# A change to a kernel

A Trainium2 kernel in Tile for eight cores. Each change is traced through the code before it is run; then its result is given, and at the end why.

## The inputs

From the reference program:

~~~python
kernel_name = 'mk_conv_preact_d2_conv_nchw512_33f758'
~~~

The reference program's inputs, by name, type and shape, before any split over the cores:

~~~text
x: bfloat16 [16, 512, 64, 64]
L0_conv_W: bfloat16 [512, 537]
L0_conv_bias: bfloat16 [512]
L1_conv_w1: bfloat16 [32, 512]
L1_conv_b1: bfloat16 [32]
L1_conv_w2: bfloat16 [512, 32]
L1_conv_b2: bfloat16 [512]
~~~

## The kernel

This version passes the check below.

~~~python
import numpy as np
import ml_dtypes
from concourse import mybir
from concourse.libnrt import get_dma_mask_from_physical, logical_to_physical_core_id
from concourse.libnrt import PhysicalAddress
from contextlib import ExitStack
import concourse.bass as bass
BF = mybir.dt.bfloat16
F32 = mybir.dt.float32
ET = mybir.EngineType
OP = mybir.AluOpType
AF = mybir.ActivationFunctionType
NEG = -3.0e38
Q = 1024
def input_shard_spec():
    return {"x": (("core_a", "core_b", "hbm"), None, None, None)}
def selectors():
    sel = np.zeros((128, 32 * 25 + 103), np.float32)
    for pr in range(2):
        for pc in range(16):
            for di in range(5):
                for dj in range(5):
                    sel[(pr + di) * 20 + pc + dj, (pr * 16 + pc) * 25 + di * 5 + dj] = 1.0
    return sel
def kernel(tc, ins, outs):
    nc = tc.nc
    x, out = ins["x"], outs[0]
    W, bias = ins["L0_conv_W"], ins["L0_conv_bias"]
    w1, b1, w2, b2 = ins["L1_conv_w1"], ins["L1_conv_b1"], ins["L1_conv_w2"], ins["L1_conv_b2"]
    xv = x.rearrange("b (c p) h w -> b c p (h w)", p=128)
    ov = out.rearrange("b (c p) h w -> b c p (h w)", p=128)
    oall = out.rearrange("(s b) (c p) h w -> b c p s (h w)", b=2, p=128)
    sel_h = nc.inline_tensor(selectors().astype(ml_dtypes.bfloat16))
    id_np = np.eye(128, dtype=np.float32)
    id_h = nc.inline_tensor(id_np.astype(ml_dtypes.bfloat16))
    grp_np = np.kron(np.eye(8, dtype=np.float32), np.full((16, 16), 1.0 / 16, np.float32))
    grp_h = nc.inline_tensor(grp_np)
    io_h = nc.inline_tensor(np.broadcast_to(np.arange(7, dtype=np.float32), (128, 4, 7)).copy())
    ones_np = np.zeros((128, 128), np.float32)
    ones_np[:25] = 1.0
    ones_h = nc.inline_tensor(ones_np.astype(ml_dtypes.bfloat16))
    with ExitStack() as es:
        cst = es.enter_context(tc.sbuf_pool(name="cst", bufs=1))
        big = es.enter_context(tc.sbuf_pool(name="big", bufs=1))
        xp = es.enter_context(tc.sbuf_pool(name="xp", bufs=7))
        wk = es.enter_context(tc.sbuf_pool(name="wk", bufs=2))
        sm = es.enter_context(tc.sbuf_pool(name="sm", bufs=2))
        dr = es.enter_context(tc.tile_pool(name="dr", bufs=8, space=bass.MemoryType.DRAM))
        psA = es.enter_context(tc.psum_pool(name="psA", bufs=4))
        psB = es.enter_context(tc.psum_pool(name="psB", bufs=4))
        fes = ExitStack()
        fx = fes.enter_context(tc.sbuf_pool(name="fx", bufs=1))
        fw = fes.enter_context(tc.sbuf_pool(name="fw", bufs=2))
        def ps(shape=(128, 512), dt=F32):
            return psA.tile(list(shape), dt, name="ps", tag="ps")
        def psb(shape=(128, 512)):
            return psB.tile(list(shape), F32, name="cb", tag="cb")
        xt = {}
        def load_x(b, cs=range(4)):
            for c in cs:
                t = xp.tile([128, 4096], BF, name="xt", tag="xt")
                eng = nc.sync if c % 2 == 0 or b else nc.scalar
                eng.dma_start(out=t[:], in_=xv[b, c])
                xt[b, c] = t
        nc.scalar.preload_act_table_set("natural_log_exp_and_others")
        load_x(0)
        ident = cst.tile([128, 128], BF, name="ident")
        nc.sync.dma_start(out=ident[:], in_=id_h[:])
        grp = cst.tile([128, 128], F32, name="grp")
        nc.sync.dma_start(out=grp[:], in_=grp_h[:])
        sel = fx.tile([128, 903], BF, name="sel")
        nc.sync.dma_start(out=sel[:], in_=sel_h[:])
        kio = cst.tile([128, 4, 7], F32, name="kio")
        nc.scalar.dma_start(out=kio[:], in_=io_h[:])
        small = cst.tile([128, 8], BF, name="small")
        nc.gpsimd.dma_start(out=small[:, 0:4], in_=bias.rearrange("(c p) -> p c", p=128))
        nc.gpsimd.dma_start(out=small[:, 4:8], in_=b2.rearrange("(c p) -> p c", p=128))
        b1r = cst.tile([32, 1], BF, name="b1r")
        nc.gpsimd.dma_start(out=b1r[:], in_=b1.rearrange("(e o) -> e o", o=1))
        bb = cst.tile([128, 8], F32, name="bb")
        nc.vector.tensor_copy(out=bb[:], in_=small[:])
        b1f = cst.tile([32, 1], F32, name="b1f")
        nc.vector.tensor_copy(out=b1f[:], in_=b1r[:])
        eps6 = cst.tile([128, 1], F32, name="eps6")
        nc.vector.memset(eps6[:], 1e-6)
        eps5 = cst.tile([128, 1], F32, name="eps5")
        nc.vector.memset(eps5[:], 1e-5)
        ones = cst.tile([128, 128], BF, name="ones")
        nc.sync.dma_start(out=ones[:], in_=ones_h[:])
        gt = fx.tile([128, 21760 + 16], BF, name="gt")
        nc.gpsimd.memset(gt[:, 21760:21776], 0.0)
        gf = gt[:, 0:21760]
        g = gf.rearrange("p (c C r w) -> p c C r w", c=4, C=4, r=68)
        nc.gpsimd.memset(g[:, :, :, 0:2, :], 0.0)
        nc.gpsimd.memset(g[:, :, :, 66:68, :], 0.0)
        nc.gpsimd.memset(g[:, :, 0, 2:66, 0:2], 0.0)
        nc.gpsimd.memset(g[:, :, 3, 2:66, 18:20], 0.0)
        P = []
        for k in range(1, 7):
            p_t = big.tile([128, 64, 66], BF, name=f"P{k}")
            nc.gpsimd.memset(p_t[:, :, 0:1], NEG)
            nc.gpsimd.memset(p_t[:, :, 65:66], NEG)
            P.append(p_t)
        HA = big.tile([128, 66, 64], BF, name="HA")
        nc.gpsimd.memset(HA[:, 0:1, :], NEG)
        nc.gpsimd.memset(HA[:, 65:66, :], NEG)
        HB = big.tile([128, 65, 64], BF, name="HB")
        nc.gpsimd.memset(HB[:, 0:1, :], NEG)
        nc.gpsimd.memset(HB[:, 64:65, :], NEG)
        wraw = HB[:].rearrange("p a b -> p (a b)")[:, 64:64 + 2148].rearrange("p (o c) -> p o c", o=4)
        nc.scalar.dma_start(out=wraw, in_=W.rearrange("(o p) c -> p o c", p=128))
        HAf = HA[:].rearrange("p a b -> p (a b)")
        w1r = HAf[0:32, 64:576]
        nc.gpsimd.dma_start(out=w1r, in_=w1[:, :])
        w2r = HAf[:, 1024:1152].rearrange("p (c e) -> p c e", c=4)
        nc.gpsimd.dma_start(out=w2r, in_=w2.rearrange("(c p) e -> p c e", p=128))
        gsn = fx.tile([128, 64, 64], BF, name="gsn")
        WT = fx.tile([128, 4, 512], BF, name="WT")
        W25 = fx.tile([128, 512], BF, name="W25")
        nc.vector.memset(W25[:], 0.0)
        w1T = cst.tile([128, 4, 32], F32, name="w1T")
        w2T = cst.tile([32, 512], F32, name="w2T")
        for k in range(4):
            pt = ps((128, 512), BF)
            for o in range(4):
                nc.tensor.transpose(pt[:, o * 128:(o + 1) * 128], wraw[:, o, k * 128:(k + 1) * 128], ident[:])
            nc.scalar.copy(out=WT[:, k, :], in_=pt[:])
        pt = ps((128, 512), BF)
        for o in range(4):
            nc.tensor.transpose(pt[0:25, o * 128:(o + 1) * 128], wraw[:, o, 512:537], ident[:])
        nc.scalar.copy(out=W25[0:25, :], in_=pt[0:25, :])
        pt = ps((128, 512), BF)
        for k in range(4):
            nc.tensor.transpose(pt[:, k * 32:(k + 1) * 32], w1r[:, k * 128:(k + 1) * 128], ident[0:32, 0:32])
        nc.scalar.copy(out=w1T[:], in_=pt[:, 0:128].rearrange("p (k e) -> p k e", k=4))
        pt = ps((128, 512), BF)
        for k in range(4):
            nc.tensor.transpose(pt[0:32, k * 128:(k + 1) * 128], w2r[:, k, :], ident[:])
        nc.scalar.copy(out=w2T[:], in_=pt[0:32, :])
        def group_stats(me, tag):
            pg = ps((128, 8))
            nc.tensor.matmul(pg[:], lhsT=grp[:], rhs=me[:].rearrange("p c t -> p (c t)"), start=True, stop=True)
            gm = sm.tile([128, 4, 2], F32, name="gm" + tag)
            nc.vector.tensor_copy(out=gm[:], in_=pg[:].rearrange("p (c t) -> p c t", t=2))
            r = sm.tile([128, 4], F32, name="r" + tag)
            nc.vector.tensor_tensor(out=r[:], in0=gm[:, :, 0], in1=gm[:, :, 0], op=OP.mult)
            nc.vector.tensor_tensor(out=r[:], in0=gm[:, :, 1], in1=r[:], op=OP.subtract)
            nc.scalar.activation(out=r[:], in_=r[:], func=AF.Ln, bias=eps5[:])
            nc.scalar.activation(out=r[:], in_=r[:], func=AF.Exp, scale=-0.5)
            return gm, r
        mes = {}
        def stats(b, cs=range(4)):
            if b not in mes:
                mes[b] = sm.tile([128, 4, 2], F32, name="me")
            me = mes[b]
            for c in cs:
                if b == 0 and c < 3:
                    st = sm.tile([128, 8, 6], F32, name="st")
                    for i in range(8):
                        nc.vector.bn_stats(out=st[:, i, :], in_=xt[b, c][:, i * 512:(i + 1) * 512])
                    nc.vector.bn_aggr(out=me[:, c, :], in_=st[:].rearrange("p a b -> p (a b)"))
                    sq1 = sm.tile([128, 1], F32, name="sq1")
                    nc.vector.tensor_tensor(out=sq1[:], in0=me[:, c, 0:1], in1=me[:, c, 0:1], op=OP.mult)
                    nc.vector.tensor_tensor(out=me[:, c, 1:2], in0=me[:, c, 1:2], in1=sq1[:], op=OP.add)
                else:
                    ac = sm.tile([128, 2, 4], F32, name="ac")
                    for i in range(4):
                        jk = fw.tile([128, 1024], BF, name="v")
                        nc.scalar.activation(out=jk[:], in_=xt[b, c][:, i * 1024:(i + 1) * 1024], func=AF.Copy, accum_out=ac[:, 0, i:i + 1])
                        jk = fw.tile([128, 1024], BF, name="v")
                        nc.scalar.activation(out=jk[:], in_=xt[b, c][:, i * 1024:(i + 1) * 1024], func=AF.Square, accum_out=ac[:, 1, i:i + 1])
                    nc.vector.tensor_reduce(out=me[:, c, :], in_=ac[:], op=OP.add, axis=mybir.AxisListType.X)
                    nc.vector.tensor_scalar(out=me[:, c, :], in0=me[:, c, :], scalar1=1.0 / 4096, scalar2=None, op0=OP.mult)
        def front(b):
            me = mes[b]
            gm, r = group_stats(me, "a")
            nb = sm.tile([128, 4], F32, name="nb")
            nc.vector.scalar_tensor_tensor(out=nb[:], in0=gm[:, :, 0], scalar=-1.0, in1=r[:], op0=OP.mult, op1=OP.mult)
            for c in range(4):
                x3 = xt[b, c][:].rearrange("p (h w) -> p h w", h=64)
                for C in range(4):
                    lo, hi = max(0, 16 * C - 2), min(64, 16 * C + 18)
                    o0 = lo - (16 * C - 2)
                    if b == 1 or c == 3:
                        nc.scalar.activation(out=g[:, c, C, 2:66, o0:o0 + hi - lo], in_=x3[:, :, lo:hi], func=AF.Identity,
                                             bias=nb[:, c:c + 1], scale=r[:, c:c + 1])
                        continue
                    nc.vector.tensor_scalar(out=g[:, c, C, 2:66, o0:o0 + hi - lo], in0=x3[:, :, lo:hi],
                                            scalar1=gm[:, c, 0:1], scalar2=r[:, c:c + 1], op0=OP.subtract, op1=OP.mult)
            gview = gsn[:].rearrange("p (R pr) (C pc) -> p pr pc R C", pr=2, pc=16)
            for h in range(2):
                T = fw.tile([128, 64, 32], BF, name="T")
                for j in range(4):
                    pt = psb() if b == 0 else ps()
                    for i in range(16):
                        R, C = h * 16 + j * 4 + i // 4, i % 4
                        for c in range(4):
                            nc.tensor.matmul(pt[:, i * 32:(i + 1) * 32], lhsT=gt[:, ((c * 4 + C) * 68 + 2 * R) * 20:((c * 4 + C) * 68 + 2 * R) * 20 + 128],
                                             rhs=g[:, c, C, 2 * R + 2:2 * R + 4, 2:18], start=(c == 0), stop=(c == 3))
                    nc.scalar.copy(out=T[:, j * 16:(j + 1) * 16, :], in_=pt[:].rearrange("p (a b) -> p a b", a=16))
                for j in range(4):
                    ph = psA.tile([128, 8, 64], F32, name="ph", tag="ps")
                    for i in range(8):
                        nc.tensor.matmul(ph[:, i, :], lhsT=sel[:, (j * 8 + i) * 25:(j * 8 + i) * 25 + 128], rhs=T[:, :, j * 8 + i], start=True, stop=True)
                    sq = fw.tile([128, 512], BF, name="sq", bufs=1)
                    nc.scalar.activation(out=sq[:], in_=ph[:].rearrange("p a b -> p (a b)"), func=AF.Square)
                    pn = ps()
                    nc.tensor.matmul(pn[:], lhsT=ones[:], rhs=sq[:], start=True, stop=True)
                    nrm = fw.tile([128, 512], F32, name="nrm")
                    nc.scalar.activation(out=pn[:], in_=pn[:], func=AF.Ln, bias=eps6[:])
                    nc.scalar.activation(out=nrm[:], in_=pn[:], func=AF.Exp, scale=-0.5)
                    nc.vector.tensor_tensor(out=gview[:, j // 2, 8 * (j % 2):8 * (j % 2) + 8, 16 * h:16 * h + 16, :],
                                            in0=ph[:].rearrange("p a (R C) -> p a R C", R=16),
                                            in1=nrm[:].rearrange("p (a R C) -> p a R C", a=8, R=16), op=OP.mult)
            me2 = sm.tile([128, 4, 2], F32, name="me2")
            for o in range(4):
                osl = slice(o * 128, (o + 1) * 128)
                a1 = sm.tile([128, 8], F32, name="a1")
                a2 = sm.tile([128, 4], F32, name="a2")
                y = xt[b, o]
                for t2 in range(4):
                    v = fw.tile([128, 1024], BF, name="v")
                    for tt in range(2):
                        t = t2 * 2 + tt
                        pm = ps()
                        for k in range(4):
                            nc.tensor.matmul(pm[:], lhsT=WT[:, k, osl], rhs=g[:, k, :, 2 + 8 * t:10 + 8 * t, 2:18].rearrange("p C r c -> p r C c"), start=(k == 0), stop=False)
                        nc.tensor.matmul(pm[:], lhsT=W25[:, osl], rhs=gsn[:, 8 * t:8 * t + 8, :], start=False, stop=True)
                        nc.scalar.activation(out=v[:, tt * 512:(tt + 1) * 512], in_=pm[:], func=AF.Relu, bias=bb[:, o:o + 1], accum_out=a1[:, t:t + 1])
                    ysl = y[:, t2 * 1024:(t2 + 1) * 1024]
                    nc.vector.tensor_tensor(out=ysl, in0=ysl, in1=v[:], op=OP.add)
                    nc.scalar.activation(out=v[:], in_=ysl, func=AF.Square, accum_out=a2[:, t2:t2 + 1])
                nc.vector.tensor_reduce(out=me2[:, o, 0:1], in_=a1[:], op=OP.add, axis=mybir.AxisListType.X)
                nc.vector.tensor_reduce(out=me2[:, o, 1:2], in_=a2[:], op=OP.add, axis=mybir.AxisListType.X)
            nc.vector.tensor_scalar(out=me2[:], in0=me2[:], scalar1=1.0 / 4096, scalar2=None, op0=OP.mult)
            nc.vector.tensor_tensor(out=me2[:, :, 0], in0=me2[:, :, 0], in1=me[:, :, 0], op=OP.add)
            gm2, r2 = group_stats(me2, "b")
            gap = sm.tile([128, 4], F32, name="gap")
            nc.vector.tensor_tensor(out=gap[:], in0=me2[:, :, 0], in1=gm2[:, :, 0], op=OP.subtract)
            nc.vector.tensor_tensor(out=gap[:], in0=gap[:], in1=r2[:], op=OP.mult)
            ph1 = ps((32, 1))
            for c in range(4):
                nc.tensor.matmul(ph1[:], lhsT=w1T[:, c, :], rhs=gap[:, c:c + 1], start=(c == 0), stop=(c == 3))
            hm = sm.tile([32, 1], F32, name="hm")
            nc.scalar.activation(out=hm[:], in_=ph1[:], func=AF.Relu, bias=b1f[:])
            ph2 = ps((128, 4))
            for c in range(4):
                nc.tensor.matmul(ph2[:, c:c + 1], lhsT=w2T[:, c * 128:(c + 1) * 128], rhs=hm[:], start=True, stop=True)
            s = sm.tile([128, 4], F32, name="s")
            nc.vector.tensor_tensor(out=s[:], in0=ph2[:], in1=bb[:, 4:8], op=OP.add)
            nc.vector.tensor_scalar(out=s[:], in0=s[:], scalar1=0.0, scalar2=None, op0=OP.max)
            qf = sm.tile([128, 4], F32, name="qf")
            ge = sm.tile([128, 4, 5], F32, name="ge")
            nc.vector.tensor_tensor(out=ge[:], in0=s[:].rearrange("p (c o) -> p c o", o=1).broadcast_to([128, 4, 5]), in1=kio[:, :, 1:6], op=OP.is_ge)
            nc.vector.tensor_reduce(out=qf[:], in_=ge[:], op=OP.add, axis=mybir.AxisListType.X)
            q1 = sm.tile([128, 4], F32, name="q1")
            nc.vector.tensor_scalar(out=q1[:], in0=qf[:], scalar1=1.0, scalar2=None, op0=OP.add)
            fb = sm.tile([128, 4], F32, name="fb")
            fs = sm.tile([128, 4], F32, name="fs")
            nc.vector.tensor_tensor(out=fb[:], in0=s[:], in1=qf[:], op=OP.subtract)
            nc.vector.tensor_tensor(out=fb[:], in0=fb[:], in1=r2[:], op=OP.mult)
            nc.vector.tensor_tensor(out=fs[:], in0=q1[:], in1=s[:], op=OP.subtract)
            nc.vector.tensor_tensor(out=fs[:], in0=fs[:], in1=r2[:], op=OP.mult)
            e1 = sm.tile([128, 4, 7], F32, name="e1")
            e2 = sm.tile([128, 4, 7], F32, name="e2")
            def bc(a):
                return a[:].rearrange("p (c o) -> p c o", o=1).broadcast_to([128, 4, 7])
            nc.vector.tensor_tensor(out=e1[:], in0=kio[:], in1=bc(qf), op=OP.is_equal)
            nc.vector.tensor_tensor(out=e1[:], in0=e1[:], in1=bc(fs), op=OP.mult)
            nc.vector.tensor_tensor(out=e2[:], in0=kio[:], in1=bc(q1), op=OP.is_equal)
            nc.vector.tensor_tensor(out=e2[:], in0=e2[:], in1=bc(fb), op=OP.mult)
            nc.vector.tensor_tensor(out=e1[:], in0=e1[:], in1=e2[:], op=OP.add)
            nc.vector.tensor_scalar(out=fb[:], in0=r2[:], scalar1=1.0, scalar2=None, op0=OP.add)
            nc.vector.tensor_tensor(out=e1[:, :, 0], in0=e1[:, :, 0], in1=fb[:], op=OP.add)
            cc_ = sm.tile([128, 4], F32, name="cc_")
            nc.vector.tensor_tensor(out=cc_[:], in0=gm2[:, :, 0], in1=r2[:], op=OP.mult)
            nc.vector.tensor_scalar(out=cc_[:], in0=cc_[:], scalar1=-2.0, scalar2=None, op0=OP.mult)
            return e1, cc_
        def pools(b, c, coef, cc_):
            y = xt[b, c]
            y3 = y[:].rearrange("p (h w) -> p h w", h=64)
            tt = nc.vector.tensor_tensor
            MX = OP.max
            M = HB[:, 1:64, :].rearrange("p a b -> p (a b)").rearrange("p (h w) -> p h w", h=64)
            tt(out=M, in0=y3[:, :, 0:63], in1=y3[:, :, 1:64], op=MX)
            tt(out=HA[:, 1:65, 1:63], in0=M[:, :, 0:62], in1=M[:, :, 1:63], op=MX)
            nc.vector.tensor_copy(out=HA[:, 1:65, 0:64:63], in_=M[:, :, 0:63:62])
            tt(out=HB[:, 1:64, :], in0=HA[:, 1:64, :], in1=HA[:, 2:65, :], op=MX)
            tt(out=P[0][:, :, 1:65], in0=HB[:, 0:64, :], in1=HB[:, 1:65, :], op=MX)
            for k in range(1, 6):
                tt(out=HA[:, 1:65, :], in0=P[k - 1][:, :, 0:64], in1=P[k - 1][:, :, 2:66], op=MX)
                tt(out=P[k][:, :, 1:65], in0=HA[:, 0:64, :], in1=HA[:, 2:66, :], op=MX)
            dg = wk.tile([128, 7, 128], BF, name="dg")
            for k in range(7):
                nc.scalar.activation(out=dg[:, k, :], in_=ident[:], func=AF.Copy, scale=coef[:, c, k:k + 1])
            for half in range(2):
                pm = [psb() for _ in range(4)]
                order = [0, 1, 2, 3, 4, 5, 6] if half == 0 else [6, 0, 1, 2, 3, 4, 5]
                for k in order:
                    for i in range(4):
                        t = half * 4 + i
                        rhs = y[:, t * 512:(t + 1) * 512] if k == 0 else P[k - 1][:, 8 * t:8 * t + 8, 1:65]
                        nc.tensor.matmul(pm[i][:], lhsT=dg[:, k, :], rhs=rhs, start=(k == order[0]), stop=(k == order[-1]))
                for i in range(4):
                    t = half * 4 + i
                    nc.scalar.activation(out=y[:, t * 512:(t + 1) * 512], in_=pm[i][:], func=AF.Identity, bias=cc_[:, c:c + 1])
        def send(b, c, lp, Q):
            y = xt[b, c]
            for q in range(4096 // Q):
                sl = slice(q * Q, (q + 1) * Q)
                if lp is dr:
                    lt = dr.tile([7, 128, Q], BF, name="dland")
                    slot = lambda i: lt[i]
                    src = lt[:, :, :].rearrange("s p q -> p s q")
                else:
                    lt = lp.tile([128, 7, Q], BF, name="land")
                    slot = lambda i: lt[:, i]
                    src = lt[:]
                with tc.collective(replica_groups=[list(range(8))], shared_outs=[lt[:]], sems=1, alternate_barrier_sems=True) as cc:
                    (recv,) = cc.sems
                    for arm in tc.SwitchCoreId([ET.Pool, ET.SP], n=128):
                        r = arm.logical % 8
                        root = arm.logical - r
                        rp = PhysicalAddress.from_phys(logical_to_physical_core_id(root))
                        if r == 0:
                            n = 0
                            for s in range(1, 8):
                                sp = logical_to_physical_core_id(root + s)
                                n += bin(get_dma_mask_from_physical(sp, arm.pa.phys)).count("1")
                            cc.wait_entry_barrier(synchronizes=[lt[:]])
                            cc.wait_inc(recv, n, acquire=[lt[:]])
                            nc.sync.dma_start(out=ov[b, c, :, sl], in_=y[:, sl])
                            nc.sync.dma_start(out=oall[b, c, :, 1:, sl], in_=src)
                        else:
                            cc.remote_dma(
                                slot(r - 1), y[:, sl], remote_sem=recv, pid=rp.pnc, routing_id=rp.rid,
                                dma_engine_mask=get_dma_mask_from_physical(arm.pa.phys, rp.phys),
                            )
        stats(0)
        coef0 = front(0)
        load_x(1, [0, 1, 2])
        stats(1, [0, 1, 2])
        pools(0, 0, *coef0)
        send(0, 0, dr, 2048)
        load_x(1, [3])
        stats(1, [3])
        coef1 = front(1)
        for c in range(1, 4):
            pools(0, c, *coef0)
            send(0, c, dr, 2048)
        fes.close()
        lp = es.enter_context(tc.sbuf_pool(name="lp", bufs=5))
        for c in range(4):
            pools(1, c, *coef1)
            send(1, c, lp, 1024)
~~~

## The check

Each version is built for the chip and then run in the instruction-level simulator with its race detector on. The run must end, and the outputs must be finite and agree with the reference within bounds. A version can fail by a data race, a semaphore race, a deadlock, NaN or inf, wrong values, a read of memory that it has not written, or a refusal by the build. The simulator fills memory that was never written with NaN and refuses most reads of bytes that still belong to an earlier tile. Tile gives a tile its slot at its first write; tiles of one tag take their slots in the order in which the code first writes them, while other ready work may be reordered; a deadlock over slots is found when the kernel is built.

## Change 1, to the kernel above

~~~diff
--- before.py
+++ after.py
@@ -36,13 +36,13 @@
     grp_np = np.kron(np.eye(8, dtype=np.float32), np.full((16, 16), 1.0 / 16, np.float32))
     grp_h = nc.inline_tensor(grp_np)
     io_h = nc.inline_tensor(np.broadcast_to(np.arange(7, dtype=np.float32), (128, 4, 7)).copy())
-    ones_np = np.zeros((128, 128), np.float32)
-    ones_np[:25] = 1.0
+    ones_np = np.zeros((128, 224), np.float32)
+    ones_np[:25, 96:128] = 1.0
     ones_h = nc.inline_tensor(ones_np.astype(ml_dtypes.bfloat16))
     with ExitStack() as es:
         cst = es.enter_context(tc.sbuf_pool(name="cst", bufs=1))
         big = es.enter_context(tc.sbuf_pool(name="big", bufs=1))
-        xp = es.enter_context(tc.sbuf_pool(name="xp", bufs=7))
+        xp = es.enter_context(tc.sbuf_pool(name="xp", bufs=8))
         wk = es.enter_context(tc.sbuf_pool(name="wk", bufs=2))
         sm = es.enter_context(tc.sbuf_pool(name="sm", bufs=2))
         dr = es.enter_context(tc.tile_pool(name="dr", bufs=8, space=bass.MemoryType.DRAM))
@@ -63,30 +63,15 @@
                 eng.dma_start(out=t[:], in_=xv[b, c])
                 xt[b, c] = t
         nc.scalar.preload_act_table_set("natural_log_exp_and_others")
+        ident = cst.tile([128, 128], BF, name="ident")
+        nc.scalar.dma_start(out=ident[:], in_=id_h[:])
         load_x(0)
-        ident = cst.tile([128, 128], BF, name="ident")
-        nc.sync.dma_start(out=ident[:], in_=id_h[:])
         grp = cst.tile([128, 128], F32, name="grp")
         nc.sync.dma_start(out=grp[:], in_=grp_h[:])
-        sel = fx.tile([128, 903], BF, name="sel")
-        nc.sync.dma_start(out=sel[:], in_=sel_h[:])
-        kio = cst.tile([128, 4, 7], F32, name="kio")
-        nc.scalar.dma_start(out=kio[:], in_=io_h[:])
-        small = cst.tile([128, 8], BF, name="small")
-        nc.gpsimd.dma_start(out=small[:, 0:4], in_=bias.rearrange("(c p) -> p c", p=128))
-        nc.gpsimd.dma_start(out=small[:, 4:8], in_=b2.rearrange("(c p) -> p c", p=128))
-        b1r = cst.tile([32, 1], BF, name="b1r")
-        nc.gpsimd.dma_start(out=b1r[:], in_=b1.rearrange("(e o) -> e o", o=1))
-        bb = cst.tile([128, 8], F32, name="bb")
-        nc.vector.tensor_copy(out=bb[:], in_=small[:])
-        b1f = cst.tile([32, 1], F32, name="b1f")
-        nc.vector.tensor_copy(out=b1f[:], in_=b1r[:])
         eps6 = cst.tile([128, 1], F32, name="eps6")
         nc.vector.memset(eps6[:], 1e-6)
         eps5 = cst.tile([128, 1], F32, name="eps5")
         nc.vector.memset(eps5[:], 1e-5)
-        ones = cst.tile([128, 128], BF, name="ones")
-        nc.sync.dma_start(out=ones[:], in_=ones_h[:])
         gt = fx.tile([128, 21760 + 16], BF, name="gt")
         nc.gpsimd.memset(gt[:, 21760:21776], 0.0)
         gf = gt[:, 0:21760]
@@ -107,36 +92,53 @@
         HB = big.tile([128, 65, 64], BF, name="HB")
         nc.gpsimd.memset(HB[:, 0:1, :], NEG)
         nc.gpsimd.memset(HB[:, 64:65, :], NEG)
-        wraw = HB[:].rearrange("p a b -> p (a b)")[:, 64:64 + 2148].rearrange("p (o c) -> p o c", o=4)
-        nc.scalar.dma_start(out=wraw, in_=W.rearrange("(o p) c -> p o c", p=128))
-        HAf = HA[:].rearrange("p a b -> p (a b)")
-        w1r = HAf[0:32, 64:576]
-        nc.gpsimd.dma_start(out=w1r, in_=w1[:, :])
-        w2r = HAf[:, 1024:1152].rearrange("p (c e) -> p c e", c=4)
-        nc.gpsimd.dma_start(out=w2r, in_=w2.rearrange("(c p) e -> p c e", p=128))
         gsn = fx.tile([128, 64, 64], BF, name="gsn")
+        nc.gpsimd.memset(gsn[:], 0.0)
+        sel = fx.tile([128, 903], BF, name="sel")
+        ones = cst.tile([128, 224], BF, name="ones")
+        kio = cst.tile([128, 4, 7], F32, name="kio")
+        small = cst.tile([128, 8], BF, name="small")
+        bb = cst.tile([128, 8], F32, name="bb")
+        b1f = cst.tile([32, 1], F32, name="b1f")
         WT = fx.tile([128, 4, 512], BF, name="WT")
         W25 = fx.tile([128, 512], BF, name="W25")
-        nc.vector.memset(W25[:], 0.0)
         w1T = cst.tile([128, 4, 32], F32, name="w1T")
         w2T = cst.tile([32, 512], F32, name="w2T")
-        for k in range(4):
+        def setup():
+            nc.sync.dma_start(out=sel[:], in_=sel_h[:])
+            wraw = HB[:].rearrange("p a b -> p (a b)")[:, 64:64 + 2148].rearrange("p (o c) -> p o c", o=4)
+            nc.sync.dma_start(out=wraw, in_=W.rearrange("(o p) c -> p o c", p=128))
+            nc.sync.dma_start(out=ones[:], in_=ones_h[:])
+            HAf = HA[:].rearrange("p a b -> p (a b)")
+            w1r = HAf[0:32, 64:576]
+            nc.sync.dma_start(out=w1r, in_=w1[:, :])
+            w2r = HAf[:, 1024:1152].rearrange("p (c e) -> p c e", c=4)
+            nc.sync.dma_start(out=w2r, in_=w2.rearrange("(c p) e -> p c e", p=128))
+            nc.sync.dma_start(out=kio[:], in_=io_h[:])
+            nc.gpsimd.dma_start(out=small[:, 0:4], in_=bias.rearrange("(c p) -> p c", p=128))
+            nc.gpsimd.dma_start(out=small[:, 4:8], in_=b2.rearrange("(c p) -> p c", p=128))
+            b1r = cst.tile([32, 1], BF, name="b1r")
+            nc.gpsimd.dma_start(out=b1r[:], in_=b1.rearrange("(e o) -> e o", o=1))
+            nc.gpsimd.tensor_copy(out=bb[:], in_=small[:])
+            nc.gpsimd.tensor_copy(out=b1f[:], in_=b1r[:])
+            nc.gpsimd.memset(W25[:], 0.0)
+            for k in range(4):
+                pt = ps((128, 512), BF)
+                for o in range(4):
+                    nc.tensor.transpose(pt[:, o * 128:(o + 1) * 128], wraw[:, o, k * 128:(k + 1) * 128], ident[:])
+                nc.vector.tensor_copy(out=WT[:, k, :], in_=pt[:])
             pt = ps((128, 512), BF)
             for o in range(4):
-                nc.tensor.transpose(pt[:, o * 128:(o + 1) * 128], wraw[:, o, k * 128:(k + 1) * 128], ident[:])
-            nc.scalar.copy(out=WT[:, k, :], in_=pt[:])
-        pt = ps((128, 512), BF)
-        for o in range(4):
-            nc.tensor.transpose(pt[0:25, o * 128:(o + 1) * 128], wraw[:, o, 512:537], ident[:])
-        nc.scalar.copy(out=W25[0:25, :], in_=pt[0:25, :])
-        pt = ps((128, 512), BF)
-        for k in range(4):
-            nc.tensor.transpose(pt[:, k * 32:(k + 1) * 32], w1r[:, k * 128:(k + 1) * 128], ident[0:32, 0:32])
-        nc.scalar.copy(out=w1T[:], in_=pt[:, 0:128].rearrange("p (k e) -> p k e", k=4))
-        pt = ps((128, 512), BF)
-        for k in range(4):
-            nc.tensor.transpose(pt[0:32, k * 128:(k + 1) * 128], w2r[:, k, :], ident[:])
-        nc.scalar.copy(out=w2T[:], in_=pt[0:32, :])
+                nc.tensor.transpose(pt[0:25, o * 128:(o + 1) * 128], wraw[:, o, 512:537], ident[:])
+            nc.vector.tensor_copy(out=W25[0:25, :], in_=pt[0:25, :])
+            pt = ps((128, 512), BF)
+            for k in range(4):
+                nc.tensor.transpose(pt[:, k * 32:(k + 1) * 32], w1r[:, k * 128:(k + 1) * 128], ident[0:32, 0:32])
+            nc.vector.tensor_copy(out=w1T[:], in_=pt[:, 0:128].rearrange("p (k e) -> p k e", k=4))
+            pt = ps((128, 512), BF)
+            for k in range(4):
+                nc.tensor.transpose(pt[0:32, k * 128:(k + 1) * 128], w2r[:, k, :], ident[:])
+            nc.vector.tensor_copy(out=w2T[:], in_=pt[0:32, :])
         def group_stats(me, tag):
             pg = ps((128, 8))
             nc.tensor.matmul(pg[:], lhsT=grp[:], rhs=me[:].rearrange("p c t -> p (c t)"), start=True, stop=True)
@@ -154,82 +156,105 @@
                 mes[b] = sm.tile([128, 4, 2], F32, name="me")
             me = mes[b]
             for c in cs:
-                if b == 0 and c < 3:
+                xc = xt[b, c]
+                if b == 0 and c < 2:
                     st = sm.tile([128, 8, 6], F32, name="st")
                     for i in range(8):
-                        nc.vector.bn_stats(out=st[:, i, :], in_=xt[b, c][:, i * 512:(i + 1) * 512])
+                        nc.vector.bn_stats(out=st[:, i, :], in_=xc[:, i * 512:(i + 1) * 512])
                     nc.vector.bn_aggr(out=me[:, c, :], in_=st[:].rearrange("p a b -> p (a b)"))
                     sq1 = sm.tile([128, 1], F32, name="sq1")
                     nc.vector.tensor_tensor(out=sq1[:], in0=me[:, c, 0:1], in1=me[:, c, 0:1], op=OP.mult)
                     nc.vector.tensor_tensor(out=me[:, c, 1:2], in0=me[:, c, 1:2], in1=sq1[:], op=OP.add)
+                    continue
+                ac = sm.tile([128, 2, 4], F32, name="ac")
+                nc.gpsimd.memset(ac[:], 0.0)
+                def pe_sum(src, dst):
+                    p1 = ps()
+                    for i in range(8):
+                        nc.tensor.matmul(p1[:], lhsT=ident[:], rhs=src(i), start=(i == 0), stop=(i == 7))
+                    jk = fw.tile([128, 512], BF, name="v")
+                    nc.scalar.activation(out=jk[:], in_=p1[:], func=AF.Copy, accum_out=dst)
+                pe_sum(lambda i: xc[:, i * 512:(i + 1) * 512], ac[:, 0, 0:1])
+                if b == 0 and c == 3:
+                    for hh in range(2):
+                        nc.vector.tensor_tensor(out=P[4][:, hh * 32:hh * 32 + 32, 1:65], in0=xc[:, hh * 2048:(hh + 1) * 2048].rearrange("p (h w) -> p h w", h=32),
+                                                in1=xc[:, hh * 2048:(hh + 1) * 2048].rearrange("p (h w) -> p h w", h=32), op=OP.mult)
+                    pe_sum(lambda i: P[4][:, 8 * i:8 * i + 8, 1:65], ac[:, 1, 0:1])
                 else:
-                    ac = sm.tile([128, 2, 4], F32, name="ac")
-                    for i in range(4):
-                        jk = fw.tile([128, 1024], BF, name="v")
-                        nc.scalar.activation(out=jk[:], in_=xt[b, c][:, i * 1024:(i + 1) * 1024], func=AF.Copy, accum_out=ac[:, 0, i:i + 1])
-                        jk = fw.tile([128, 1024], BF, name="v")
-                        nc.scalar.activation(out=jk[:], in_=xt[b, c][:, i * 1024:(i + 1) * 1024], func=AF.Square, accum_out=ac[:, 1, i:i + 1])
-                    nc.vector.tensor_reduce(out=me[:, c, :], in_=ac[:], op=OP.add, axis=mybir.AxisListType.X)
-                    nc.vector.tensor_scalar(out=me[:, c, :], in0=me[:, c, :], scalar1=1.0 / 4096, scalar2=None, op0=OP.mult)
+                    for hh in range(2):
+                        jk = fw.tile([128, 2048], BF, name="T", bufs=1)
+                        nc.scalar.activation(out=jk[:], in_=xc[:, hh * 2048:(hh + 1) * 2048], func=AF.Square, accum_out=ac[:, 1, hh:hh + 1])
+                nc.vector.tensor_reduce(out=me[:, c, :], in_=ac[:], op=OP.add, axis=mybir.AxisListType.X)
+                nc.vector.tensor_scalar(out=me[:, c, :], in0=me[:, c, :], scalar1=1.0 / 4096, scalar2=None, op0=OP.mult)
         def front(b):
             me = mes[b]
             gm, r = group_stats(me, "a")
             nb = sm.tile([128, 4], F32, name="nb")
             nc.vector.scalar_tensor_tensor(out=nb[:], in0=gm[:, :, 0], scalar=-1.0, in1=r[:], op0=OP.mult, op1=OP.mult)
-            for c in range(4):
-                x3 = xt[b, c][:].rearrange("p (h w) -> p h w", h=64)
-                for C in range(4):
-                    lo, hi = max(0, 16 * C - 2), min(64, 16 * C + 18)
-                    o0 = lo - (16 * C - 2)
+            for C in range(4):
+                lo, hi = max(0, 16 * C - 2), min(64, 16 * C + 18)
+                o0 = lo - (16 * C - 2)
+                for c in range(4):
+                    x3 = xt[b, c][:].rearrange("p (h w) -> p h w", h=64)
                     if b == 1 or c == 3:
                         nc.scalar.activation(out=g[:, c, C, 2:66, o0:o0 + hi - lo], in_=x3[:, :, lo:hi], func=AF.Identity,
                                              bias=nb[:, c:c + 1], scale=r[:, c:c + 1])
                         continue
                     nc.vector.tensor_scalar(out=g[:, c, C, 2:66, o0:o0 + hi - lo], in0=x3[:, :, lo:hi],
                                             scalar1=gm[:, c, 0:1], scalar2=r[:, c:c + 1], op0=OP.subtract, op1=OP.mult)
-            gview = gsn[:].rearrange("p (R pr) (C pc) -> p pr pc R C", pr=2, pc=16)
+            gview = gsn[:].rearrange("p (R pr) (C pc) -> p pr pc C R", pr=2, pc=16)
             for h in range(2):
-                T = fw.tile([128, 64, 32], BF, name="T")
+                T = fw.tile([128, 64, 32], BF, name="T", bufs=1)
                 for j in range(4):
                     pt = psb() if b == 0 else ps()
                     for i in range(16):
-                        R, C = h * 16 + j * 4 + i // 4, i % 4
+                        n = j * 16 + i
+                        C, R = 2 * h + n // 32, n % 32
                         for c in range(4):
-                            nc.tensor.matmul(pt[:, i * 32:(i + 1) * 32], lhsT=gt[:, ((c * 4 + C) * 68 + 2 * R) * 20:((c * 4 + C) * 68 + 2 * R) * 20 + 128],
+                            o0 = ((c * 4 + C) * 68 + 2 * R) * 20
+                            nc.tensor.matmul(pt[:, i * 32:(i + 1) * 32], lhsT=gt[:, o0:o0 + 128],
                                              rhs=g[:, c, C, 2 * R + 2:2 * R + 4, 2:18], start=(c == 0), stop=(c == 3))
-                    nc.scalar.copy(out=T[:, j * 16:(j + 1) * 16, :], in_=pt[:].rearrange("p (a b) -> p a b", a=16))
-                for j in range(4):
-                    ph = psA.tile([128, 8, 64], F32, name="ph", tag="ps")
-                    for i in range(8):
-                        nc.tensor.matmul(ph[:, i, :], lhsT=sel[:, (j * 8 + i) * 25:(j * 8 + i) * 25 + 128], rhs=T[:, :, j * 8 + i], start=True, stop=True)
-                    sq = fw.tile([128, 512], BF, name="sq", bufs=1)
-                    nc.scalar.activation(out=sq[:], in_=ph[:].rearrange("p a b -> p (a b)"), func=AF.Square)
-                    pn = ps()
-                    nc.tensor.matmul(pn[:], lhsT=ones[:], rhs=sq[:], start=True, stop=True)
-                    nrm = fw.tile([128, 512], F32, name="nrm")
+                    cp = nc.vector.tensor_copy if b == 0 else nc.scalar.copy
+                    cp(out=T[:, j * 16:(j + 1) * 16, :], in_=pt[:].rearrange("p (a b) -> p a b", a=16))
+                for jj in range(2):
+                    pn = psb() if b == 0 else ps()
+                    phs = []
+                    for i2 in range(2):
+                        j = jj * 2 + i2
+                        ph = psA.tile([128, 8, 64], F32, name="ph", tag="ps")
+                        phs.append(ph)
+                        for i in range(8):
+                            o0 = (j * 8 + i) * 25
+                            nc.tensor.matmul(ph[:, i, :], lhsT=sel[:, o0:o0 + 128], rhs=T[:, :, j * 8 + i], start=True, stop=True)
+                        sq = fw.tile([128, 512], BF, name="sq")
+                        nc.scalar.activation(out=sq[:], in_=ph[:].rearrange("p a b -> p (a b)"), func=AF.Square)
+                        nc.tensor.matmul(pn[:], lhsT=ones[:, 96 - 32 * i2:224 - 32 * i2], rhs=sq[:], start=(i2 == 0), stop=(i2 == 1))
+                    nrm = fw.tile([128, 512], F32, name="nrm", bufs=1)
                     nc.scalar.activation(out=pn[:], in_=pn[:], func=AF.Ln, bias=eps6[:])
                     nc.scalar.activation(out=nrm[:], in_=pn[:], func=AF.Exp, scale=-0.5)
-                    nc.vector.tensor_tensor(out=gview[:, j // 2, 8 * (j % 2):8 * (j % 2) + 8, 16 * h:16 * h + 16, :],
-                                            in0=ph[:].rearrange("p a (R C) -> p a R C", R=16),
-                                            in1=nrm[:].rearrange("p (a R C) -> p a R C", a=8, R=16), op=OP.mult)
+                    for i2 in range(2):
+                        j = jj * 2 + i2
+                        nc.vector.tensor_tensor(out=gview[0:32, j // 2, 8 * (j % 2):8 * (j % 2) + 8, 2 * h:2 * h + 2, :],
+                                                in0=phs[i2][0:32].rearrange("p a (C R) -> p a C R", C=2),
+                                                in1=nrm[32 * i2:32 * i2 + 32].rearrange("p (a C R) -> p a C R", a=8, C=2), op=OP.mult)
             me2 = sm.tile([128, 4, 2], F32, name="me2")
             for o in range(4):
                 osl = slice(o * 128, (o + 1) * 128)
                 a1 = sm.tile([128, 8], F32, name="a1")
-                a2 = sm.tile([128, 4], F32, name="a2")
+                a2 = sm.tile([128, 2], F32, name="a2")
                 y = xt[b, o]
-                for t2 in range(4):
-                    v = fw.tile([128, 1024], BF, name="v")
-                    for tt in range(2):
-                        t = t2 * 2 + tt
-                        pm = ps()
-                        for k in range(4):
-                            nc.tensor.matmul(pm[:], lhsT=WT[:, k, osl], rhs=g[:, k, :, 2 + 8 * t:10 + 8 * t, 2:18].rearrange("p C r c -> p r C c"), start=(k == 0), stop=False)
-                        nc.tensor.matmul(pm[:], lhsT=W25[:, osl], rhs=gsn[:, 8 * t:8 * t + 8, :], start=False, stop=True)
-                        nc.scalar.activation(out=v[:, tt * 512:(tt + 1) * 512], in_=pm[:], func=AF.Relu, bias=bb[:, o:o + 1], accum_out=a1[:, t:t + 1])
-                    ysl = y[:, t2 * 1024:(t2 + 1) * 1024]
+                for t in range(8):
+                    v = fw.tile([128, 512], BF, name="v")
+                    pm = ps()
+                    for k in range(4):
+                        nc.tensor.matmul(pm[:], lhsT=WT[:, k, osl], rhs=g[:, k, :, 2 + 8 * t:10 + 8 * t, 2:18].rearrange("p C r c -> p r C c"), start=(k == 0), stop=False)
+                    nc.tensor.matmul(pm[:], lhsT=W25[:, osl], rhs=gsn[:, 8 * t:8 * t + 8, :], start=False, stop=True)
+                    nc.scalar.activation(out=v[:], in_=pm[:], func=AF.Relu, bias=bb[:, o:o + 1], accum_out=a1[:, t:t + 1])
+                    ysl = y[:, t * 512:(t + 1) * 512]
                     nc.vector.tensor_tensor(out=ysl, in0=ysl, in1=v[:], op=OP.add)
-                    nc.scalar.activation(out=v[:], in_=ysl, func=AF.Square, accum_out=a2[:, t2:t2 + 1])
+                for hh in range(2):
+                    jk = fw.tile([128, 2048], BF, name="T", bufs=1)
+                    nc.scalar.activation(out=jk[:], in_=y[:, hh * 2048:(hh + 1) * 2048], func=AF.Square, accum_out=a2[:, hh:hh + 1])
                 nc.vector.tensor_reduce(out=me2[:, o, 0:1], in_=a1[:], op=OP.add, axis=mybir.AxisListType.X)
                 nc.vector.tensor_reduce(out=me2[:, o, 1:2], in_=a2[:], op=OP.add, axis=mybir.AxisListType.X)
             nc.vector.tensor_scalar(out=me2[:], in0=me2[:], scalar1=1.0 / 4096, scalar2=None, op0=OP.mult)
@@ -337,14 +362,13 @@
                                 dma_engine_mask=get_dma_mask_from_physical(arm.pa.phys, rp.phys),
                             )
         stats(0)
+        setup()
         coef0 = front(0)
-        load_x(1, [0, 1, 2])
-        stats(1, [0, 1, 2])
+        load_x(1)
         pools(0, 0, *coef0)
+        stats(1)
+        coef1 = front(1)
         send(0, 0, dr, 2048)
-        load_x(1, [3])
-        stats(1, [3])
-        coef1 = front(1)
         for c in range(1, 4):
             pools(0, c, *coef0)
             send(0, c, dr, 2048)
~~~

### Trace

1. The diff, hunk by hunk.
- Hunk 1: `ones_np` goes to 224 columns with a block of ones at `[:25, 96:128]`; pool `xp` goes from 7 to 8 bufs.
- Hunk 2: `ident` loads first, on the scalar queue; the loads of `sel`, `kio`, `small`, `b1r` and `ones` move out.
- Hunk 3: `gsn` gets a memset; `setup()` takes over weight loads, transposes and PSUM copies, the copies now on VectorE; the small converts and the `W25` memset go to GpSimd.
- Hunk 4: `stats` sums through PE (`ps` tag), with scratch in `P[4]`, tag `v` (512 wide) and tag `T` (`bufs=1`). `front` reorders its loops, indexes gsn by C then R, pairs two `ph` tiles under one `pn`, has `sq` with 2 bufs and `nrm` with 1, and squares in halves.
- Hunk 5: `setup()` is called after `stats(0)`; `load_x(1)` is whole; `stats(1)` and `front(1)` come before `send(0, 0, ...)`. The tail with `fes.close()` and `lp` (`bufs=5`) is unchanged.

2. Norm matrix. For i2=0 the slice `96:224` puts the ones at columns 0..31, so the sum lands in `pn` partitions 0..31. For i2=1 the slice `64:192` puts them at 32..63. Both matmuls write all 128 partitions and 512 columns, start on the first and stop on the second; the unwanted blocks add zero. `nrm[32*i2:32*i2+32]` reads the matching block. `phs[i2][0:32]` is PSUM and `nrm` is SBUF, so there is one PSUM input, and the two SBUF inputs of different quadrants that the Trainium skill's VectorE page warns about do not arise.

3. Are gsn rows 32..127 defined? `nc.gpsimd.memset(gsn[:], 0.0)` writes them, and the result fills 0..31. Rows 25..31 hold finite products of neighbouring selections, met by zero rows of `W25` from its memset. The zero memset precedes the copy to `W25[0:25]`, and tracked write order keeps that.

4. Index order in T. At h=0, j=0, i=0, n=0 gives C=0, R=0; at j=2, i=0, n=32 gives C=1, R=0; at h=1, j=3, i=15, n=63 gives C=3, R=31. The output splits 64 as `(C R)` with C=2, and gview carries `2*h:2*h+2` for C and all 32 R. The orders agree.

5. PSUM slots in the paired loop. With b=1, one `pn` and two `ph` share tag `ps` of four slots; three live tiles fit. With b=0, `pn` comes from `cb`. In `pe_sum` each accumulation finishes before `jk` drains it. No cycle appears here.

6. Moved reads. `wraw` is written in `setup()` by a sync DMA before the transposes, inside HB between the edge memsets; `ident` is loaded before `stats(0)` uses it in `pe_sum`. `P[4]` interior is written by both `hh` halves before its matmuls read it. `ac` is zeroed before the partial accumulations, so its four-wide reduce has no unwritten column. PSUM bf16 reads by VectorE are legal by the PSUM page.

7. Buffering of x. With 8 `xp` slots, all of b=0 and b=1 hold slots at once, so `load_x(1)` waits on no release and moving `send(0, 0, ...)` after `front(1)` does not make a slot wait on it.

8. Space during the front phase, bytes per partition, tiles rounded to 32.
- cst: 256 + 512 + 128 + 448 + 512 + 2048 plus six small tiles at 32 = 4096.
- big: 6 × 8448 + 8448 + 8320 = 67456.
- xp: 8 × 8192 = 65536.
- wk: 2 × 1792 = 3584.
- sm: 192 + 96 + 128 + 128 + 19 × 32 = 1152, times 2 = 2304.
- fx: 1824 + 43552 + 8192 + 4096 + 1024 = 58688.
- fw: v 2048, T 4096, sq 2048, nrm 2048 = 10240.
The sum is 211904. The Trainium skill's SBUF page gives 224 KiB active less 16 KiB of descriptor scratch: 212992. This phase fits with 1088 to spare.

9. Space after `fes.close()`. Does the freed room still hold `lp`? The permanent pools are 4096 + 67456 + 65536 + 3584 + 2304 = 142976, leaving 70016. `lp = es.enter_context(tc.sbuf_pool(name="lp", bufs=5))` holds `lt = lp.tile([128, 7, Q], BF, name="land")` with Q=1024, since the call is `send(1, c, lp, 1024)`. One slot is 7 × 1024 × 2 = 14336; five are 71680. That is 1664 more than the room.

10. Could the rounding account for the shortfall? Without any rounding cst is 3950 and sm is 2 × 864 = 1728, so the permanent part is 142254 and the room is 70738, still 942 below 71680. Before the change `xp` was 57344 and `ones` 256, which gave 78400 of room, so five slots fitted; the extra `xp` buffer takes 8192 and `ones` takes 192. The savings in `fw` do not help, because `fw` is already closed when `lp` opens.

11. Could less scratch be reserved? The kernel issues DMAs from `nc.gpsimd`, whose descriptor rings live in that carveout, so the 16 KiB is in use. The exact limit is stated only as about 208 KiB, which leaves a small doubt.

12. Weighing. The paired norm, the reordered gsn and the moved setup all trace as consistent. The shortfall for `lp` does not depend on any schedule and is met while building, before a value is computed. The forecast is that the build refuses the kernel for lack of SBUF space when the five `land` slots are placed beside eight `xt` slots.

Verdict before the run: the build refuses it (chance of passing: 10 in 100).

### Result

The version was refused by the build.

~~~text
ValueError: Not enough space for pool "lp" with 70 kb per partition, max_allocated=0 in MemoryType.SB. There was 68.21875 kb per partition left
Pool allocated at kernel.py:409
~~~

## Trying a fix

Step 9 found this: `lp` wants five 14336-byte `land` slots, the message's 70 kb, against 68.21875 kb left, 1824 bytes short. The repair must free that in the permanent pools. `w2T`, 2048 bytes, is read only in `front`, so it can live in `fx`.

~~~diff
--- before.py
+++ after.py
@@ -104,5 +104,5 @@
         W25 = fx.tile([128, 512], BF, name="W25")
         w1T = cst.tile([128, 4, 32], F32, name="w1T")
-        w2T = cst.tile([32, 512], F32, name="w2T")
+        w2T = fx.tile([32, 512], F32, name="w2T")
         def setup():
             nc.sync.dma_start(out=sel[:], in_=sel_h[:])
~~~

Moving `w2T` leaves the front-phase total unchanged, and after `fes.close()` the room becomes 70.21875 kb against 70, with 224 bytes to spare. Its last read is in `front(1)`, before the close, and Tile orders the reuse of its bytes. All buffer counts stay. What remains is a race or slot fault that the refusal hid, since nothing past the allocation has run; the trace's other steps make that the smaller risk. Chance of passing: 85 in 100.

The patched version passed the check.

The pass confirms that `w2T`'s bytes closed the shortage and that no second fault hid behind the refusal; nothing was run on a chip. The patch cures the fault for the check, adds no explicit ordering and gives up no buffer of the change. "The repair must free that in the permanent pools" is too strong: a smaller request would also fit the room, such as four `land` slots (57344 bytes). The 70.21875 kb is computed, not reported.

## Why change 1 failed

The rule is in the message: an SBUF pool opens only if its whole size fits the room left by the pools still open. Before the change, seven `xt` slots and the narrower `ones` protected the `lp` line. They left 8384 bytes more, about 78240, where five `land` slots need 71680. The space cut from `fw` could not stand in for that, since `fes.close()` had released it.

On a chip. The build refuses this version, so no program exists and nothing reaches a chip.

The trace in hindsight. The forecast was right, and by the true cause; step 9 decided it.

Step 9 is false in "leaving 70016" and "1664 more than the room": the message's 68.21875 kb is 69856 bytes, so 1824 were missing. The limit of 212992 was taken from a size given only approximately; the tile sums recount, and the printed lines do not explain the 160 bytes. The 1088 in step 8, and the 70738, 942 and 78400 in step 10, rest on the same limit and are off by the same 160 bytes.

The result settles the doubt in step 11: the limit is not large enough to save the version. The patched version's pass supports steps 2 to 7 on the paired norm, the reordered `gsn` and the moved setup, which it keeps.

To carry over. When a change adds a slot to a pool that stays open, or widens a tile in one, add up the space again for every pool opened later, here `lp` after `fes.close()`; savings in a pool already closed by then do not help it.
